# A change to a kernel

A Trainium2 kernel in raw Bass. Each change is traced through the code before it is run; then its result is given, and at the end why.

## The inputs

From the reference program:

~~~python
kernel_name = 'mk_perceiver_d2_seqx_r8_18cf1c'
~~~

The reference program's inputs, by name, type and shape:

~~~text
x: float32 [1, 64, 256]
ctx_512: float32 [1, 6272, 64]
L0_xattn_Wq: float32 [256, 256]
L0_xattn_Wkv_expand: float32 [512, 64]
L0_xattn_Wout: float32 [256, 256]
L0_attn_gamma: float32 [256]
L0_attn_beta: float32 [256]
L0_attn_W_in: float32 [1024, 256]
L0_attn_W_out: float32 [256, 512]
L0_attn_dt: float32 [512]
L0_ffn_Wg: float32 [8, 256, 256]
L0_ffn_Wu: float32 [8, 256, 256]
L0_ffn_Wd: float32 [8, 256, 256]
L0_ffn_Ga: float32 [2, 256, 64]
L0_ffn_Gb: float32 [2, 64, 256]
L0_ffn_Ua: float32 [2, 256, 64]
L0_ffn_Ub: float32 [2, 64, 256]
L0_ffn_Da: float32 [2, 256, 64]
L0_ffn_Db: float32 [2, 64, 256]
L0_ffn_Wr: float32 [256, 8]
L0_ffn_temperature: float32 [1]
L1_xattn_Wq: float32 [2048, 256]
L1_xattn_w_kc_q: float32 [16, 128, 192]
L1_xattn_w_kc_kv: float32 [16, 128, 64]
L1_xattn_W_qr: float32 [16, 192, 64]
L1_xattn_W_kr: float32 [16, 64, 64]
L1_xattn_Wo: float32 [256, 2048]
L1_attn_W_attn: float32 [256, 768]
L1_attn_b_attn: float32 [768]
L1_attn_W_proj: float32 [256, 256]
L1_attn_b_proj: float32 [256]
L1_ffn_router_w: float32 [32, 256]
L1_ffn_w_gate: float32 [32, 256, 96]
L1_ffn_w_up: float32 [32, 256, 96]
L1_ffn_w_down: float32 [32, 96, 256]
~~~

## The kernel

This version passes the check below. Parts that the changes do not touch are left out, as marked.

~~~python
from contextlib import ExitStack
import math
import numpy as np
import concourse.bass as bass
from concourse import mybir
F32 = mybir.dt.float32
F32R = mybir.dt.float32r
BF16 = mybir.dt.bfloat16
ALU = mybir.AluOpType
ACT = mybir.ActivationFunctionType
AX = mybir.AxisListType.X
P = 128
S = 64
D = 256
DC = D // P
EPS = 1e-5
FMAX = float(np.finfo(np.float32).max)
A_HD, A_NH = 16, 16
B_INNER = 512
C_E, C_F, C_R, C_LORA = 8, 256, 64, 2
GOLDEN_CENTER = 1.0 / math.e
GOLDEN_LOWER = 0.5 - math.log(4.0 / 3.0)
GOLDEN_UPPER = 0.5
CTX, L = 6272, 64
NT = CTX // P
X_H, X_K, X_CQ, X_R = 16, 128, 192, 64
X_HALF = X_CQ // 2
E_HD, E_NH = 8, 32
F_E, F_K, F_I = 32, 8, 96
GRP = 2
GH = X_H // GRP
GQ = GH * S
QT = GQ // P
BODY = 7
NPASS = NT // BODY
KEYS_FIRST = 8
KGROUPS = -(-NT // 4)
CHUNK = BODY * P
HALF = CHUNK // 2
HALVES = ((0, 4), (4, BODY))
F_STEPS = F_E // 4
BANK = 512
C_ID, C_CAUS, C_ADDA, C_ADDE, C_PAR, C_BLKA, C_BLKE, C_ROPE, C_ONE, C_NH = (
    0, 128, 192, 256, 320, 322, 330, 346, 602, 666)
C_N = 672
def constants():
    c = np.zeros((P, C_N), np.float32)
# ... lines 48 to 66 left out
def rope(length, dim, each=2):
    inv = (1.0 / np.float32(10000.0) ** (np.arange(0, dim, 2, dtype=np.float32) / np.float32(dim)))
    f = np.arange(length, dtype=np.float32)[:, None] * inv.astype(np.float32)[None, :]
    return (np.repeat(np.sin(f), each, axis=-1).astype(np.float32),
            np.repeat(np.cos(f), each, axis=-1).astype(np.float32))
SLOT = (0, 1, 2, 0, 1, 2, 1)
SLOT_AGE = (4, 2, 4, 3, 3, 3, 2)
SPLIT = (0, 1, 2, 3, 0, 1, 2)
SPLIT_AGE = (3, 3, 3, 7, 4, 4, 4)
C_PAIR = (1, 2, 3, 0)
QK_BANK = (5, 3, 4, 6)
QHK_BANK = (6, 1)
QBIG_BANK = ((2, 4), (0, 3))
Q_BANK = (2, 1)
LAG = 2
MAX_AFTER = (1, 1, 1, 1, 1, 1, 2)
NORMS = ("a", "b", "b2", "c", "d", "e", "f")
W = dict(start=18, a_norm=0, xT=4, a_softmax=3, a_probs=3, a_o=2, a_oT=2, b_norm=10, b_gate=4, keys=3,
         max=6, max_row=4, den=5, e_norm=13, e_softmax=26, e_probs=5, e_o=2, e_oT=2, f_norm=12)
LOADS = dict(x=1, cst=1, actx=2, awkv=1, awq=1, awo=1, b=3, bw=2, lora=1, cgu=1, cdown=1, ctx=1,
             rope=1, wr=2, wo=2, wq=1, kcq=1, fwr=1, ebias=2, ew=2, fgu=1, fdown=1)
def build(nc, dram, out):
    with ExitStack() as ctx:
        base = -(-nc.sbuf_base // 64) * 64
        width = (nc.sbuf_usable_end - base) // 4 - 16
        ctx.enter_context(nc.sbuf_tensor("arena", [P, width], F32))
        def at(name, col, shape, dtype=F32):
            assert col + math.prod(shape[1:]) <= width, name
            return nc.alloc_sbuf_tensor_at(name, shape, dtype, offset=base + 4 * col)
# ... lines 96 to 105 left out
        VEC = R10 + C_N + 3 * D + 2 * P
        WORK = VEC + 512
        l0_gu = at("l0_gu", R1, [P, DC, C_E, 2 * C_F])
        l0_down = at("l0_down", R1 + 8192, [P, DC, C_E, D])
# ... lines 110 to 117 left out
        x_kckv = at("x_kckv", R2 + 7168, [P, X_H, L])
        l1_down = at("l1_down", R2, [F_I, F_E, D])
        x_wo = at("x_wo", R3, [P, X_H, D])
# ... lines 121 to 131 left out
        keys = at("keys", R5, [P, CTX], F32R)
# ... lines 133 to 142 left out
        q_hh = at("q_hh", R7 + 3328, [P, X_H * S], F32R)
# ... lines 144 to 150 left out
        c_midT = at("c_midT", R8 + 1024, [P, 4, 2, P])
# ... lines 152 to 156 left out
        key_max = at("key_max", R9 + 2560, [P, QT, 2 * NPASS])
# ... lines 158 to 163 left out
        nrm = at("nrm", R10 + C_N + D, [S, D])
        nrm2 = at("nrm2", R10 + C_N + 2 * D, [S, D])
        xT = at("xT", R10 + C_N + 3 * D, [P, DC, 2, S])
# ... lines 167 to 180 left out
        def cols(w, rows=P):
            used[0] += w
            assert used[0] <= 512
            return vec[0:rows, used[0] - w:used[0]]
# ... lines 185 to 199 left out
        ps = ctx.enter_context(nc.psum_tensor("ps", [P, 8 * BANK], F32))
        def bank(b, n=BANK, start=0, rows=slice(0, P)):
            return ps[rows, b * BANK + start:b * BANK + start + n]
        sems = {}
        def ev(name):
            if name not in sems:
                sems[name] = ctx.enter_context(nc.semaphore(name))
            return sems[name]
        def loaded(eng, name):
            eng.wait_ge(ev("ld_" + name), 16 * LOADS[name])
        steps = {"dve": 0}
        def link(eng, ins):
            steps["dve"] += 1
            ins.then_inc(ev("dve_step"), 1)
            eng.wait_ge(ev("dve_step"), steps["dve"])
# ... lines 215 to 221 left out
        def _(sp):
            def load(name, dst, src):
                sp.dma_start(dst, src).then_inc(ev("ld_" + name), 16)
            load("x", res[:, :], dram["x"])
            load("cst", cst[:, :], dram["cst"])
# ... lines 227 to 250 left out
            load("ebias", e_bp[:, :], dram["e_bp"].partition_broadcast(S))
            sp.wait_ge(ev("q_low"), GRP)
            sp.wait_ge(ev("wo_fold_psum"), X_H // 2)
            load("ew", e_w[:, :, :], dram["e_w"])
            load("ew", e_wp[:, :, :], dram["e_wp"])
# ... lines 256 to 260 left out
        @block.gpsimd
        def _(pool):
            def norm_scale(t):
                pool.wait_ge(ev("variance"), 1 + NORMS.index(t))
                pool.tensor_tensor(rstd, var_eps, cst[0:S, C_NH:C_NH + 1], ALU.pow).then_inc(ev("rstd"), 1)
            loaded(pool, "cst")
            norm_scale("a")
            norm_scale("b")
            norm_scale("b2")
            norm_scale("c")
            loaded(pool, "ctx")
            loaded(pool, "rope")
            half = L // 2
            pairs = ctx_sb[:, :, :].rearrange("p t (f e) -> p t f e", e=2)
            sin, cos = rope_sb[:, 0, :, :], rope_sb[:, 1, :, :]
            pool.tensor_tensor(kv[:, :, :].rearrange("p t (f e) -> p t f e", e=2), pairs,
                               cos.unsqueeze(3).broadcast_to([P, NT, half, 2]), ALU.mult).then_inc(ev("rope_cos"), 1)
            for a, b in ((0, half), (half, 0)):
                pool.tensor_tensor(
                    turned[:, :, a:a + half].rearrange("p t (f e) -> p t f e", e=2),
                    ctx_sb[:, :, b:b + half].rearrange("p t (f e) -> p t f e", e=2),
                    sin[:, :, a // 2:a // 2 + half // 2].unsqueeze(3).broadcast_to([P, NT, half // 2, 2]),
                    ALU.mult).then_inc(ev("rope_sin"), 1)
            pool.wait_ge(ev("rope_cos"), 1)
            pool.wait_ge(ev("rope_sin"), 2)
            pool.tensor_tensor(kv[:, :, 0:half], kv[:, :, 0:half], turned[:, :, 0:half],
                               ALU.subtract).then_inc(ev("roped"), 1)
            pool.tensor_tensor(kv[:, :, half:L], kv[:, :, half:L], turned[:, :, half:L],
                               ALU.add).then_inc(ev("roped"), 1)
            norm_scale("d")
            def stage_kv(g, i, half):
                a, b = HALVES[half]
                n = i * 2 + (g * 2 * NPASS + half)
                src = kv[:, bass.ds(i * BODY + a, b - a), :] if not isinstance(i, int) else \
                    kv[:, i * BODY + a:i * BODY + b, :]
                free = i * BODY + (g * NT - (BODY - b))
                if not isinstance(free, int) or free > 0:
                    pool.wait_ge(ev("weighted"), free)
                pool.tensor_copy(st_kv[:, a:b, :], src).then_inc(ev("kv_staging"), 1)
                pool.tensor_copy(st_kvh[:, a:b, 0:L], src).then_inc(ev("kv_staging"), 1)
                pool.wait_ge(ev("kv_staging"), 2 * n + 2)
                pool.tensor_tensor(st_kvl[:, a:b, 0:L], st_kv[:, a:b, :], st_kvh[:, a:b, 0:L].bitcast(F32),
# ... lines 303 to 315 left out
        def _(act):
            def softmax_exp(t):
                sc = att[t]["sc"]
                act.wait_ge(ev(t + "_shifted"), 1)
                act.activation(sc[:, :, :], sc[:, :, :], ACT.Exp).then_inc(ev(t + "_exp"), 1)
            def probs_turned(t):
                pairs = att[t]["nh"] // 2
                act.wait_ge(ev(t + "_probsT_psum"), 1)
                act.activation(att[t]["pt"][:, :, :], bank(6, pairs * P).rearrange("p (j q) -> p j q", j=pairs),
                               ACT.Copy).then_inc(ev(t + "_probsT"), 1)
            act.wait_ge(ev("dt_min"), 1)
            act.activation(dt_e, dt_col, ACT.Exp, bias=dt_min, scale=-1.0).then_inc(ev("dt_exp"), 1)
# ... lines 328 to 332 left out
            for n in range(4):
# ... lines 334 to 337 left out
                act.activation(x_qk[:, n // 2, 8 * (n % 2):8 * (n % 2) + 8, :],
                               bank(QK_BANK[n], rows=slice(0, X_HALF)).rearrange("p (h d) -> p h d", h=8),
                               ACT.Copy).then_inc(ev("qk_fold"), 1)
            act.wait_ge(ev("c_logits"), 1)
            act.wait_ge(ev("temp_inv"), 1)
            act.activation(inh, bank(1, C_E), ACT.Sigmoid, scale=temp_inv).then_inc(ev("c_inh"), 1)
            act.preload_act_table(ACT.Exp)
            act.wait_ge(ev("c_dist"), 1)
            act.activation(w_zone, dist, ACT.Exp, scale=-1.0 / 0.1).then_inc(ev("c_exp"), 1)
            act.activation(fallback[:, 0:C_E], dist, ACT.Exp, scale=-1.0 / 0.3).then_inc(ev("c_exp"), 1)
            act.preload_act_table(ACT.Silu)
            act.wait_ge(ev("lora_psum"), 8)
            for j in range(C_E // 2):
                act.wait_ge(ev("c_gu"), j + 1)
                act.activation(c_mid[:, j, :], bank(2 + j, C_F), ACT.Silu).then_inc(ev("c_silu"), 1)
            act.preload_act_table(ACT.Exp)
            def keys_high(n):
                w = min(4, NT - 4 * n) * P
                act.wait_ge(ev("keysT"), n + 1)
                act.activation(keys[0:L, n * BANK:n * BANK + w], bank(n % 2, w, rows=slice(0, L)),
                               ACT.Copy).then_inc(ev("keys_high"), 1)
            for n in range(2):
                keys_high(n)
            for n in range(2):
                act.wait_ge(ev("c_midT_psum"), n + 1)
                act.activation(c_midT[:, 2 * n:2 * n + 2, :, :],
                               bank(2 + n).rearrange("p (j f q) -> p j f q", j=2, f=2),
                               ACT.Copy).then_inc(ev("c_midT"), 1)
            for n in range(2, KGROUPS):
                keys_high(n)
                if n - 2 < X_H // 2:
                    act.wait_ge(ev("wo_fold_psum"), n - 1)
                    act.activation(x_wo[0:L, 2 * (n - 2):2 * (n - 2) + 2, :],
                                   bank(2 + n % 2, rows=slice(0, L)).rearrange("p (h d) -> p h d", h=2),
                                   ACT.Copy).then_inc(ev("wo_fold"), 1)
            for n in range(2):
                act.wait_ge(ev("qhk_psum"), n + 1)
                act.activation(qhk[:, 8 * n:8 * n + 8, :], bank(QHK_BANK[n]).rearrange("p (h s) -> p h s", h=8),
                               ACT.Copy).then_inc(ev("qhk"), 1)
            for g in range(GRP):
                q, at_q = bank(Q_BANK[g], GQ, rows=slice(0, L)), slice(g * GQ, (g + 1) * GQ)
                act.wait_ge(ev("q_psum"), g + 1)
                act.activation(q_hh[0:L, at_q], q, ACT.Copy).then_inc(ev("q_high"), 1)
                act.activation(q_hh[L:2 * L, at_q], q, ACT.Copy).then_inc(ev("q_high"), 1)
            for g in range(GRP):
                def exps(i):
                    for j in range(BODY):
                        t = i * BODY + (g * NT + j)
                        scores = bank(1 + SLOT[j], GQ)
                        act.wait_ge(ev("scores"), t + 1)
                        if not (isinstance(t, int) and t < SPLIT_AGE[j]):
                            act.wait_ge(ev("weighted"), t + (1 - SPLIT_AGE[j]))
                        act.activation(probs_h[:, SPLIT[j], :], scores, ACT.Exp).then_inc(ev("probs_high"), 1)
                        if not (isinstance(t, int) and t < SLOT_AGE[j]):
                            act.wait_ge(ev("probs_low"), t + (1 - SLOT_AGE[j]))
                        act.activation(probs[:, SLOT[j], :], scores, ACT.Exp).then_inc(ev("probs"), 1)
# ... lines 394 to 396 left out
                act.wait_ge(ev("weighted"), (g + 1) * NT)
                act.activation(ctx_un[:, g, :], bank(4 * g, GQ, rows=slice(0, L + 1)),
                               ACT.Copy).then_inc(ev("ctx_un"), 1)
            softmax_exp("e")
            probs_turned("e")
# ... lines 402 to 412 left out
        def _(dve):
            def norm(t, src, dst):
                link(dve, dve.bn_stats(stats, src))
                link(dve, dve.bn_aggr(mean_var, stats))
                dve.tensor_scalar(var_eps, mean_var[:, 1:2], EPS, None, ALU.add).then_inc(ev("variance"), 1)
                dve.wait_ge(ev("rstd"), 1 + NORMS.index(t))
                dve.tensor_scalar(dst, src, mean_var[:, 0:1], rstd, ALU.subtract,
                                  ALU.mult).then_inc(ev("norm"), 1)
            def turned_twice(t, b=0):
                dve.wait_ge(ev(t + "_xT_psum"), 1)
                src = bank(b, 2 * S).rearrange("p (c s) -> p c s", c=DC).unsqueeze(2)
                dve.tensor_copy(xT[:, :, :, :], src.broadcast_to([P, DC, 2, S])).then_inc(ev(t + "_xT"), 1)
            def head_blocks(t):
                a = att[t]
# ... lines 427 to 446 left out
            def queries(t):
                dve.wait_ge(ev(t + "_q_psum"), 1)
                if t == "e":
                    for c in range(DC):
                        dve.tensor_scalar(qT[:, c, :], bank(3, S, c * S), e_bias[:, c:c + 1], None,
                                          ALU.add).then_inc(ev(t + "_q"), 1)
                else:
                    dve.tensor_copy(qT, bank(3, DC * S).rearrange("p (c s) -> p c s", c=DC)).then_inc(ev(t + "_q"), 1)
# ... lines 455 to 458 left out
                def mask(col):
                    return cst[:, col:col + S].unsqueeze(1).broadcast_to([P, nh, S])
                def each(v):
                    return v[:, 0:nh].unsqueeze(2).broadcast_to([P, nh, S])
# ... lines 463 to 465 left out
                link(dve, dve.tensor_tensor(sc[:, :, :], sc[:, :, :], mask(a["add"]), ALU.add))
# ... lines 467 to 479 left out
            def add_halves(done, count, b, last):
                dve.wait_ge(ev(done), count)
                link(dve, dve.tensor_tensor(res[:, :], bank(b, D, rows=slice(0, S)), res[:, :], ALU.add))
                ins = dve.tensor_tensor(res[:, :], bank(b, D, rows=slice(S, 2 * S)), res[:, :], ALU.add)
                if last:
                    ins.then_inc(ev("result"), 1)
                else:
                    link(dve, ins)
# ... lines 488 to 494 left out
            loaded(dve, "b")
            dve.tensor_reduce(dt_min, dt_row[:, :], AX, ALU.min).then_inc(ev("dt_min"), 1)
            dve.reciprocal(temp_inv, temp).then_inc(ev("temp_inv"), 1)
            softmax("a")
# ... lines 499 to 508 left out
            for c in range(DC):
                dve.tensor_scalar(xT[:, c, 0, :], bank(0, S, c * S), gamma[:, c:c + 1], beta[:, c:c + 1],
                                  ALU.mult, ALU.add).then_inc(ev("b_xT"), 1)
            proj = bank(1, 8 * S).rearrange("p (c s) -> p c s", c=8)
            dve.wait_ge(ev("b_proj"), 1)
            dve.tensor_scalar(b_clip[:, :, :], proj, -15.0, 15.0, ALU.max, ALU.min).then_inc(ev("b_clipped"), 1)
            link(dve, dve.tensor_tensor(b_z[:, :, :], proj[:, 0:4, :],
                                        dt_w.unsqueeze(2).broadcast_to([P, 4, S]), ALU.mult))
# ... lines 517 to 528 left out
            for e in range(C_LORA):
                for d in range(DC):
                    dve.wait_ge(ev("lora_psum"), 1 + e * DC + d)
                    dve.tensor_tensor(l0_gu[:, d, e, :], bank(2 + e * DC + d), l0_gu[:, d, e, :],
                                      ALU.add).then_inc(ev("lora_in"), 1)
            dve.wait_ge(ev("c_inh"), 1)
            dve.tensor_scalar(zone, inh, GOLDEN_LOWER, None, ALU.is_ge).then_inc(ev("c_zone"), 1)
            link(dve, dve.tensor_scalar(dist, inh, GOLDEN_CENTER, None, ALU.subtract))
            dve.scalar_tensor_tensor(dist, dist, -1.0, dist, ALU.mult, ALU.max).then_inc(ev("c_dist"), 1)
            dve.wait_ge(ev("c_zone"), 1)
            link(dve, dve.scalar_tensor_tensor(zone, inh, GOLDEN_UPPER, zone, ALU.is_le, ALU.mult))
# ... lines 540 to 542 left out
            link(dve, dve.scalar_tensor_tensor(w_zone, w_zone, 1.0, zone, ALU.mult, ALU.mult, accum_out=w_sum))
            link(dve, dve.max(top, fallback))
            link(dve, dve.tensor_scalar(no_expert, w_sum, 1e-8, None, ALU.is_lt))
            link(dve, dve.tensor_copy(taken[:, 0:2], top[:, 0:2]))
            link(dve, dve.match_replace(left, taken, fallback, -2.0))
            link(dve, dve.scalar_tensor_tensor(left[:, 0:C_E], left[:, 0:C_E], -1.5, fallback[:, 0:C_E],
                                               ALU.is_lt, ALU.mult, accum_out=w_sum))
            link(dve, dve.tensor_scalar(w_sum, w_sum, 1e-8, None, ALU.max))
            link(dve, dve.reciprocal(w_sum, w_sum))
            link(dve, dve.tensor_scalar(left[:, 0:C_E], left[:, 0:C_E], w_sum, no_expert, ALU.mult, ALU.mult))
            link(dve, dve.tensor_scalar(no_expert, no_expert, -1.0, 1.0, ALU.mult, ALU.add))
            link(dve, dve.scalar_tensor_tensor(w_zone, w_zone, no_expert, left[:, 0:C_E], ALU.mult, ALU.add,
                                               accum_out=w_sum))
            link(dve, dve.tensor_scalar(w_sum, w_sum, 1e-8, None, ALU.max))
            link(dve, dve.reciprocal(w_sum, w_sum))
            for half in range(2):
                r = slice(half * S, half * S + S)
                link(dve, dve.tensor_scalar(w_c[r, :], w_zone.rearrange("p (j e) -> p e j", e=2)[r, half, :], w_sum[r, :], None, ALU.mult))
            for j in range(C_E // 2):
                dve.wait_ge(ev("c_silu"), j + 1)
                dve.scalar_tensor_tensor(c_mid[:, j, :], c_mid[:, j, :], w_c[:, C_PAIR[j]:C_PAIR[j] + 1], bank(2 + j, C_F, C_F),
                                         ALU.mult, ALU.mult).then_inc(ev("c_mid"), 1)
            def keys_low(n):
                w = min(4, NT - 4 * n) * P
                dve.wait_ge(ev("keys_high"), n + 1)
                dve.tensor_tensor(keys[L:2 * L, n * BANK:n * BANK + w], bank(n % 2, w, rows=slice(0, L)),
                                  keys[0:L, n * BANK:n * BANK + w].bitcast(F32),
                                  ALU.subtract).then_inc(ev("keys_low"), 1)
            for n in range(KEYS_FIRST):
                keys_low(n)
            loaded(dve, "cdown")
            for e in range(C_LORA):
                for d in range(DC):
                    dve.wait_ge(ev("lora_psum"), 5 + e * DC + d)
                    dve.tensor_tensor(l0_down[:, d, e, :], bank(6 + e, D, d * D), l0_down[:, d, e, :],
                                      ALU.add).then_inc(ev("lora_in"), 1)
            add_halves("c_sum", 1, 4, False)
            norm("d", res[:, :], nrm[:, :])
            for n in range(KEYS_FIRST, KGROUPS):
                keys_low(n)
            turned_twice("d", 5)
            for n in range(2):
                hs = slice(8 * n, 8 * n + 8)
                def tab(k):
                    return rope_q[:, k, :].unsqueeze(1).broadcast_to([X_HALF, 8, S])
                lo, hi = (bank(b, rows=slice(0, X_HALF)).rearrange("p (h s) -> p h s", h=8) for b in QBIG_BANK[n])
                dve.wait_ge(ev("qbig_psum"), n + 1)
                dve.tensor_tensor(q_lo[:, hs, :], lo, tab(0), ALU.mult).then_inc(ev("q_rot"), 1)
                dve.tensor_tensor(q_hi[:, hs, :], hi, tab(1), ALU.mult).then_inc(ev("q_rot"), 1)
                dve.tensor_tensor(q_hi_sin[:, hs, :], hi, tab(2), ALU.mult).then_inc(ev("q_rot"), 1)
# ... lines 593 to 596 left out
                dve.tensor_tensor(q_hi[:, hs, :], q_hi[:, hs, :], q_lo_sin[:, hs, :],
                                  ALU.add).then_inc(ev("q_roped"), 1)
            def queries_low(g):
                at_q = slice(g * GQ, (g + 1) * GQ)
                dve.wait_ge(ev("q_high"), 2 * (g + 1))
                dve.tensor_tensor(q_lm[0:L, at_q], bank(Q_BANK[g], GQ, rows=slice(0, L)),
                                  q_hh[0:L, at_q].bitcast(F32), ALU.subtract).then_inc(ev("q_low"), 1)
            queries_low(0)
            dve.memset(st_h1[L:L + 1, :].bitcast(F32), 1.0).then_inc(ev("st_ones"), 1)
            def stage(g, i, half):
                a, b = HALVES[half]
                src = bass.ds(i * CHUNK + a * P, (b - a) * P) if not isinstance(i, int) else \
                    slice(i * CHUNK + a * P, i * CHUNK + b * P)
                free = i * BODY + (g * NT - (BODY - b))
                if not isinstance(free, int) or free > 0:
                    dve.wait_ge(ev("scores"), free)
                dve.tensor_copy(st_hl[:, a * P:b * P], keys[:, src].bitcast(F32)).then_inc(ev("staged"), 1)
                dve.tensor_copy(st_h1[0:L, a * P:b * P], keys[0:L, src].bitcast(F32)).then_inc(ev("staged"), 1)
            def maximum(g, i, m):
                n = i * 2 * QT + (g * 2 * QT * NPASS + m)
                j, k = m // 2, m % 2
                dst = key_max[:, j, bass.ds(i * 2 + k, 1)] if not isinstance(i, int) else \
                    key_max[:, j, 2 * i + k:2 * i + k + 1]
                dve.wait_ge(ev("max_scores"), n + 1)
                dve.tensor_reduce(dst, bank(4 + m % 4, HALF), AX, ALU.max).then_inc(ev("key_max"), 1)
            def low(g, i, j):
                t = i * BODY + (g * NT + j)
                dve.wait_ge(ev("probs"), t + 1)
                dve.tensor_tensor(probs_l[:, SPLIT[j], :], probs[:, SLOT[j], :],
                                  probs_h[:, SPLIT[j], :].bitcast(F32), ALU.subtract).then_inc(ev("probs_low"), 1)
            def shift(g):
                dve.wait_ge(ev("key_max"), (g + 1) * 2 * QT * NPASS)
                dve.tensor_reduce(q_max[:, :], key_max[:, :, :], AX, ALU.max).then_inc(ev("q_max"), 1)
                dve.wait_ge(ev("q_max_row"), g + 1)
                dve.tensor_scalar(q_lm[L:L + 1, g * GQ:(g + 1) * GQ], bank(5, GQ, rows=slice(L, L + 1)), -1.0,
                                  None, ALU.mult).then_inc(ev("q_shift"), 1)
            for m in range(2 * QT):
                maximum(0, 0, m)
            queries_low(1)
            with dve.Fori(1, NPASS) as i:
                for m in range(2 * QT):
                    maximum(0, i, m)
            stage(0, 0, 0)
            shift(0)
            for g in range(GRP):
                def turn(i):
                    m = 0
                    for j in range(BODY):
                        if j == 1:
                            stage(g, i, 1)
                        if j == 5 and not (isinstance(i, int) and i == NPASS - 1):
                            stage(g, i + 1, 0)
                        low(g, i, j)
                        if g + 1 < GRP:
                            for _ in range(MAX_AFTER[j]):
                                maximum(g + 1, i, m)
                                m += 1
# ... lines 654 to 709 left out
        def _(pe):
            def keep_warm(n, b):
                for _ in range(n):
                    pe.matmul(bank(b), warm_data[:, :], warm_data[:, :].unsqueeze(1).broadcast_to([P, BANK // P, P]),
                              start=True, stop=True)
            def turn_x(t, src, norm, b=0, warm=(0, 7)):
                pe.wait_ge(ev("norm"), 1 + NORMS.index(norm))
                for c in range(DC):
                    ins = pe.transpose(bank(b, S, c * S), src[:, c * P:(c + 1) * P], ident[0:S, 0:S])
                ins.then_inc(ev(t + "_xT_psum"), 1)
                keep_warm(*warm)
            def small_attention(t):
                a = att[t]
                nh, hd, pt = a["nh"], a["hd"], a["pt"]
                pairs = nh // 2
                pe.wait_ge(ev(t + "_q"), DC if t == "e" else 1)
                for c in range(DC):
                    pe.wait_ge(ev(t + "_kbd"), c + 1)
# ... lines 728 to 760 left out
            def fold_keys(n):
                half, hh = n // 2, n % 2
                r = slice(hh * S, hh * S + S)
                loaded(pe, "wr")
                for h in range(8):
                    ins = pe.matmul(bank(QK_BANK[n], L, h * L, rows=slice(0, X_HALF)),
                                    x_wqr[r, h, half * X_HALF:(half + 1) * X_HALF], x_wkr[r, h, :],
                                    start=True, stop=True)
                ins.then_inc(ev("qk_fold_psum"), 1)
# ... lines 770 to 777 left out
            pe.matmul(bank(2, D), a_ctx[:, :, :].rearrange("p e s -> p (e s)"), a_wkv[:, D:2 * D],
                      start=True, stop=True).then_inc(ev("a_v_psum"), 1)
            loaded(pe, "cst")
            keep_warm(W["a_norm"], 7)
# ... lines 782 to 810 left out
            for e in range(C_LORA):
                r = slice(e * C_R, (e + 1) * C_R)
                for d in range(DC):
                    for k in range(2):
                        ins = pe.matmul(bank(2 + e * DC + d, C_F, k * C_F),
                                        lora[r, 2 * k, d * P:(d + 1) * P], lora[r, 2 * k + 1, :],
                                        start=True, stop=True)
                    ins.then_inc(ev("lora_psum"), 1)
            for e in range(C_LORA):
                r = slice(e * C_R, (e + 1) * C_R)
                for d in range(DC):
                    pe.matmul(bank(6 + e, D, d * D), lora[r, 4, d * P:(d + 1) * P], lora[r, 5, :],
                              start=True, stop=True).then_inc(ev("lora_psum"), 1)
            turn_x("c", nrm, "c")
            pe.wait_ge(ev("c_xT"), 1)
            for d in range(DC):
                ins = pe.matmul(bank(1, C_E), xT[:, d, :, :].rearrange("p e s -> p (e s)"), c_wr[:, d, :],
                                start=(d == 0), stop=(d == DC - 1))
            ins.then_inc(ev("c_logits"), 1)
            for j in range(C_E // 2):
                pe.wait_ge(ev("lora_in"), j + 1)
                for d in range(DC):
                    for e in range(2):
                        ins = pe.matmul(bank(2 + j, rows=slice(e * S, e * S + S)), xT[:, d, 0, :],
                                        l0_gu[:, d, 2 * C_PAIR[j] + e, :], start=(d == 0), stop=(d == DC - 1))
                ins.then_inc(ev("c_gu"), 1)
            def turn_keys(n):
                if n >= 2:
                    pe.wait_ge(ev("keys_low"), n - 1)
                for t in range(4 * n, min(4 * n + 4, NT)):
                    ins = pe.transpose(bank(n % 2, P, (t % 4) * P, rows=slice(0, L)), kv[:, t, :], ident)
                ins.then_inc(ev("keysT"), 1)
            pe.wait_ge(ev("roped"), 2)
            pe.wait_ge(ev("c_inh"), 1)
            for n in range(2):
                turn_keys(n)
            for n in range(2):
                pe.wait_ge(ev("c_mid"), 2 * n + 2)
                for j in range(2 * n, 2 * n + 2):
                    for f in range(2):
                        ins = pe.transpose(bank(2 + n, P, (j % 2) * 2 * P + f * P), c_mid[:, j, f * P:(f + 1) * P],
                                           ident)
                ins.then_inc(ev("c_midT_psum"), 1)
            def fold_output(n):
                loaded(pe, "wo")
                pe.wait_ge(ev("c_midT"), 2)
                if n >= 2:
                    pe.wait_ge(ev("wo_fold"), n - 1)
                for h in range(2):
                    ins = pe.matmul(bank(2 + n % 2, D, h * D, rows=slice(0, L)), x_kckv[:, 2 * n + h, :],
                                    x_wo[:, 2 * n + h, :], start=True, stop=True)
                ins.then_inc(ev("wo_fold_psum"), 1)
            for n in range(2, KEYS_FIRST):
                turn_keys(n)
                fold_output(n - 2)
            pe.wait_ge(ev("lora_in"), 8)
            for j in range(C_E // 2):
                pe.wait_ge(ev("c_midT"), j // 2 + 1)
                for f in range(2):
                    for e in range(2):
                        ins = pe.matmul(bank(4, D, rows=slice(e * S, e * S + S)), c_midT[:, j, f, e * S:e * S + S],
                                        l0_down[:, f, 2 * C_PAIR[j] + e, :], start=(j + f == 0),
                                        stop=(j == C_E // 2 - 1 and f == 1))
            ins.then_inc(ev("c_sum"), 1)
            for n in range(KEYS_FIRST, KGROUPS):
                turn_keys(n)
                if n - 2 < X_H // 2:
                    fold_output(n - 2)
                else:
                    keep_warm(W["keys"], 7)
            turn_x("d", nrm, "d", 5, warm=(W["xT"], 7))
            loaded(pe, "wq")
            pe.wait_ge(ev("d_xT"), 1)
            for h in range(X_H):
                for d in range(DC):
                    ins = pe.matmul(bank(QHK_BANK[h // 8], S, (h % 8) * S), x_wq[:, d, h * X_K:(h + 1) * X_K],
                                    xT[:, d, 0, :], start=(d == 0), stop=(d == DC - 1))
                if h % 8 == 7:
                    ins.then_inc(ev("qhk_psum"), 1)
            loaded(pe, "kcq")
            pe.wait_ge(ev("keys_low"), KGROUPS)
            pe.wait_ge(ev("wo_fold"), X_H // 2)
            for h in range(X_H):
                if h % 8 == 0:
                    pe.wait_ge(ev("qhk"), h // 8 + 1)
                for half in range(2):
                    ins = pe.matmul(bank(QBIG_BANK[h // 8][half], S, (h % 8) * S, rows=slice(0, X_HALF)),
                                    x_kcq[:, h, half * X_HALF:(half + 1) * X_HALF], qhk[:, h, :],
                                    start=True, stop=True)
                if h % 8 == 7:
                    ins.then_inc(ev("qbig_psum"), 1)
            def last_queries(g):
                pe.wait_ge(ev("q_roped"), 2 * (g + 1))
                for h in range(g * GH, (g + 1) * GH):
                    for half, q in ((0, q_lo), (1, q_hi)):
                        ins = pe.matmul(bank(Q_BANK[g], S, (h % GH) * S, rows=slice(0, L)), x_qk[:, half, h, :],
                                        q[:, h, :], start=(half == 0), stop=(half == 1))
                ins.then_inc(ev("q_psum"), 1)
            last_queries(0)
            def max_scores(g, i, m):
                n = i * 2 * QT + (g * 2 * QT * NPASS + m)
                j, k = m // 2, m % 2
                if not isinstance(n, int) or n >= 4:
                    pe.wait_ge(ev("key_max"), n - 3)
                src = bass.ds(i * CHUNK + k * HALF, HALF) if not isinstance(i, int) else \
                    slice(i * CHUNK + k * HALF, i * CHUNK + (k + 1) * HALF)
                pe.matmul(bank(4 + m % 4, HALF), q_hh[:, g * GQ + j * P:g * GQ + (j + 1) * P], keys[:, src],
                          start=True, stop=True).then_inc(ev("max_scores"), 1)
            def max_row(g):
                pe.wait_ge(ev("q_max"), g + 1)
                for j in range(QT):
                    ins = pe.matmul(bank(5, P, j * P, rows=slice(L, L + 1)), q_max[:, j:j + 1], ident,
                                    start=True, stop=True)
                ins.then_inc(ev("q_max_row"), 1)
            pe.wait_ge(ev("q_high"), 2)
            for m in range(4):
                max_scores(0, 0, m)
            last_queries(1)
            for m in range(4, 2 * QT):
                max_scores(0, 0, m)
            with pe.Fori(1, NPASS) as i:
                for m in range(2 * QT):
                    max_scores(0, i, m)
            keep_warm(W["max"], 0)
            max_row(0)
            keep_warm(W["max_row"], 0)
            pe.wait_ge(ev("q_low"), GRP)
            for g in range(GRP):
                at_q = slice(g * GQ, (g + 1) * GQ)
                def weight(t, j, first, last):
                    acc, p_h, p_l = bank(4 * g, GQ, rows=slice(0, L + 1)), probs_h[:, SPLIT[j], :], probs_l[:, SPLIT[j], :]
                    pe.wait_ge(ev("probs_high"), t + 1)
                    pe.matmul(acc, st_kvh[:, j, :], p_h, start=first, stop=False)
                    pe.matmul(acc, st_kvl[:, j, :], p_h, start=False, stop=False)
                    pe.wait_ge(ev("probs_low"), t + 1)
                    pe.matmul(acc, st_kvh[:, j, :], p_l, start=False, stop=last).then_inc(ev("weighted"), 1)
                def passes(i):
                    first = isinstance(i, int) and i == 0
                    m = 0
                    for j in range(BODY):
                        t = i * BODY + (g * NT + j)
                        if j in (0, 4):
                            pe.wait_ge(ev("staged"), i * 4 + (g * 4 * NPASS + (2 if j == 0 else 4)))
                        if not (isinstance(t, int) and t < SLOT_AGE[j]):
                            pe.wait_ge(ev("probs"), t + (1 - SLOT_AGE[j]))
                        sc = bank(1 + SLOT[j], GQ)
                        pe.matmul(sc, st_hl[:, j * P:(j + 1) * P], q_hh[:, at_q], start=True, stop=False)
                        pe.matmul(sc, st_h1[0:L + 1, j * P:(j + 1) * P], q_lm[0:L + 1, at_q], start=False,
                                  stop=True).then_inc(ev("scores"), 1)
                        if not (first and j < LAG):
                            if (j - LAG) % BODY in (0, 4):
                                pe.wait_ge(ev("kv_staged"), i * 2 + (g * 2 * NPASS + (1 if j == LAG else 2)))
                            weight(t - LAG, (j - LAG) % BODY, first and j == LAG, False)
                        if g + 1 < GRP:
# ... lines 965 to 976 left out
                if g + 1 < GRP:
                    max_row(g + 1)
            pe.wait_ge(ev("ctx_un"), GRP)
            one = cst[L:L + 1, C_ONE:C_ONE + 1]
            for n in range(GRP * QT):
# ... lines 982 to 985 left out
            for g in range(GRP):
                pe.wait_ge(ev("den_diag"), g + 1)
                pe.matmul(bank(2 + g, GQ, rows=slice(0, L)), cst[:, C_ONE:C_ONE + L],
                          den_diag[:, :, :].rearrange("p j q -> p (j q)"), start=True,
                          stop=True).then_inc(ev("den_row"), 1)
            for g in range(GRP):
                pe.wait_ge(ev("ctx_n"), g + 1)
# ... lines 993 to 1022 left out
            def gate_up(u):
                if u >= 2:
                    pe.wait_ge(ev("f_mid"), 2 * u - 2)
                for j in range(2):
                    for d in range(DC):
                        for e in range(2):
                            ins = pe.matmul(bank(2 + u % 2, 2 * F_I, j * 2 * F_I, rows=slice(e * S, e * S + S)),
                                            xT[:, d, 0, :], l1_gu[:, d, 4 * u + 2 * j + e, :],
                                            start=(d == 0), stop=(d == DC - 1))
                ins.then_inc(ev("f_gu"), 1)
            def turn_mid(u):
                if u >= 2:
                    pe.wait_ge(ev("f_midT"), u - 1)
                for j in range(2):
                    pe.wait_ge(ev("f_mid"), 2 * u + j + 1)
                    ins = pe.transpose(bank(6 + u % 2, P, j * P, rows=slice(0, F_I)), f_mid[:, u % 2, j, :], ident)
                ins.then_inc(ev("f_midT_psum"), 1)
            def down(u):
                pe.wait_ge(ev("f_midT"), u + 1)
                for j in range(2):
                    for e in range(2):
                        ins = pe.matmul(bank(0, D, rows=slice(e * S, e * S + S)), f_midT[:, u % 2, j, e * S:e * S + S],
                                        l1_down[:, 4 * u + 2 * j + e, :], start=(u + j == 0),
                                        stop=(u == F_STEPS - 1 and j == 1))
                ins.then_inc(ev("f_down"), 1)
# ... lines 1048 to 1055 left out
def kernel(**inputs):
# ... lines 1057 to 1059 left out
    def rows(w):
        return w.reshape((w.shape[0] // P, P) + w.shape[1:]).swapaxes(0, 1)
    def halves(w):
        n = w.shape[0] // 2
        return w.reshape(2, n, *w.shape[1:]).transpose(0, 2, 1, 3).reshape(2 * w.shape[1], n, w.shape[2])
# ... lines 1065 to 1102 left out
    dram = {k: nc.dram_tensor(k, v.shape, F32, kind="ExternalInput").ap() for k, v in data.items()}
    out = nc.dram_tensor("out", (S, D), F32, kind="ExternalOutput").ap()
# ... lines 1105 to 1108 left out
~~~

## The check

Each version is built for the chip and then run in the instruction-level simulator with its race detector on. The run must end, and the outputs must be finite and agree with the reference within bounds. A version can fail by a data race, a semaphore race, a deadlock, NaN or inf, wrong values, a read of memory that it has not written, or a refusal by the build. The simulator fills memory that was never written with NaN and refuses most reads of bytes that still belong to an earlier tile.

## Change 1, to the kernel above

~~~diff
--- before.py
+++ after.py
@@ -33,8 +33,9 @@
 QT = GQ // P
 BODY = 7
 NPASS = NT // BODY
-KEYS_FIRST = 8
 KGROUPS = -(-NT // 4)
+KEYS_FIRST = 6
+KEYS_HALF = 9
 CHUNK = BODY * P
 HALF = CHUNK // 2
 HALVES = ((0, 4), (4, BODY))
@@ -75,14 +76,15 @@
 SPLIT_AGE = (3, 3, 3, 7, 4, 4, 4)
 C_PAIR = (1, 2, 3, 0)
 QK_BANK = (5, 3, 4, 6)
-QHK_BANK = (6, 1)
-QBIG_BANK = ((2, 4), (0, 3))
-Q_BANK = (2, 1)
+QHK_BANK = (6, 7)
+QBIG_BANK = ((2, 3), (4, 5))
+Q_BANK = (2, 3)
+MAX_BANK = (6, 7, 4, 5)
 LAG = 2
 MAX_AFTER = (1, 1, 1, 1, 1, 1, 2)
 NORMS = ("a", "b", "b2", "c", "d", "e", "f")
-W = dict(start=18, a_norm=0, xT=4, a_softmax=3, a_probs=3, a_o=2, a_oT=2, b_norm=10, b_gate=4, keys=3,
-         max=6, max_row=4, den=5, e_norm=13, e_softmax=26, e_probs=5, e_o=2, e_oT=2, f_norm=12)
+W = dict(start=11, a_norm=0, xT=4, d_xT=8, a_softmax=3, a_probs=3, a_o=2, a_oT=2, b_norm=10, b_gate=4,
+         max=7, q_rope=6, q_high=6, d_norm=10, max_row=4, den=5, e_norm=13, e_softmax=26, e_probs=5, e_o=2, e_oT=2, f_norm=12)
 LOADS = dict(x=1, cst=1, actx=2, awkv=1, awq=1, awo=1, b=3, bw=2, lora=1, cgu=1, cdown=1, ctx=1,
              rope=1, wr=2, wo=2, wq=1, kcq=1, fwr=1, ebias=2, ew=2, fgu=1, fdown=1)
 def build(nc, dram, out):
@@ -267,7 +269,6 @@
             norm_scale("a")
             norm_scale("b")
             norm_scale("b2")
-            norm_scale("c")
             loaded(pool, "ctx")
             loaded(pool, "rope")
             half = L // 2
@@ -281,6 +282,8 @@
                     ctx_sb[:, :, b:b + half].rearrange("p t (f e) -> p t f e", e=2),
                     sin[:, :, a // 2:a // 2 + half // 2].unsqueeze(3).broadcast_to([P, NT, half // 2, 2]),
                     ALU.mult).then_inc(ev("rope_sin"), 1)
+                if a == 0:
+                    norm_scale("c")
             pool.wait_ge(ev("rope_cos"), 1)
             pool.wait_ge(ev("rope_sin"), 2)
             pool.tensor_tensor(kv[:, :, 0:half], kv[:, :, 0:half], turned[:, :, 0:half],
@@ -357,20 +360,16 @@
                 act.activation(keys[0:L, n * BANK:n * BANK + w], bank(n % 2, w, rows=slice(0, L)),
                                ACT.Copy).then_inc(ev("keys_high"), 1)
             for n in range(2):
-                keys_high(n)
-            for n in range(2):
                 act.wait_ge(ev("c_midT_psum"), n + 1)
                 act.activation(c_midT[:, 2 * n:2 * n + 2, :, :],
                                bank(2 + n).rearrange("p (j f q) -> p j f q", j=2, f=2),
                                ACT.Copy).then_inc(ev("c_midT"), 1)
-            for n in range(2, KGROUPS):
+            for n in range(KEYS_HALF):
                 keys_high(n)
-                if n - 2 < X_H // 2:
-                    act.wait_ge(ev("wo_fold_psum"), n - 1)
-                    act.activation(x_wo[0:L, 2 * (n - 2):2 * (n - 2) + 2, :],
-                                   bank(2 + n % 2, rows=slice(0, L)).rearrange("p (h d) -> p h d", h=2),
-                                   ACT.Copy).then_inc(ev("wo_fold"), 1)
             for n in range(2):
+                if n == 1:
+                    for k in range(KEYS_HALF, KGROUPS):
+                        keys_high(k)
                 act.wait_ge(ev("qhk_psum"), n + 1)
                 act.activation(qhk[:, 8 * n:8 * n + 8, :], bank(QHK_BANK[n]).rearrange("p (h s) -> p h s", h=8),
                                ACT.Copy).then_inc(ev("qhk"), 1)
@@ -379,6 +378,11 @@
                 act.wait_ge(ev("q_psum"), g + 1)
                 act.activation(q_hh[0:L, at_q], q, ACT.Copy).then_inc(ev("q_high"), 1)
                 act.activation(q_hh[L:2 * L, at_q], q, ACT.Copy).then_inc(ev("q_high"), 1)
+            for n in range(X_H // 2):
+                act.wait_ge(ev("wo_fold_psum"), n + 1)
+                act.activation(x_wo[0:L, 2 * n:2 * n + 2, :],
+                               bank(n % 2, rows=slice(0, L)).rearrange("p (h d) -> p h d", h=2),
+                               ACT.Copy).then_inc(ev("wo_fold"), 1)
             for g in range(GRP):
                 def exps(i):
                     for j in range(BODY):
@@ -558,6 +562,12 @@
             for half in range(2):
                 r = slice(half * S, half * S + S)
                 link(dve, dve.tensor_scalar(w_c[r, :], w_zone.rearrange("p (j e) -> p e j", e=2)[r, half, :], w_sum[r, :], None, ALU.mult))
+            loaded(dve, "cdown")
+            for e in range(C_LORA):
+                for d in range(DC):
+                    dve.wait_ge(ev("lora_psum"), 5 + e * DC + d)
+                    dve.tensor_tensor(l0_down[:, d, e, :], bank(6 + e, D, d * D), l0_down[:, d, e, :],
+                                      ALU.add).then_inc(ev("lora_in"), 1)
             for j in range(C_E // 2):
                 dve.wait_ge(ev("c_silu"), j + 1)
                 dve.scalar_tensor_tensor(c_mid[:, j, :], c_mid[:, j, :], w_c[:, C_PAIR[j]:C_PAIR[j] + 1], bank(2 + j, C_F, C_F),
@@ -568,19 +578,15 @@
                 dve.tensor_tensor(keys[L:2 * L, n * BANK:n * BANK + w], bank(n % 2, w, rows=slice(0, L)),
                                   keys[0:L, n * BANK:n * BANK + w].bitcast(F32),
                                   ALU.subtract).then_inc(ev("keys_low"), 1)
-            for n in range(KEYS_FIRST):
+            for n in range(2):
                 keys_low(n)
-            loaded(dve, "cdown")
-            for e in range(C_LORA):
-                for d in range(DC):
-                    dve.wait_ge(ev("lora_psum"), 5 + e * DC + d)
-                    dve.tensor_tensor(l0_down[:, d, e, :], bank(6 + e, D, d * D), l0_down[:, d, e, :],
-                                      ALU.add).then_inc(ev("lora_in"), 1)
             add_halves("c_sum", 1, 4, False)
             norm("d", res[:, :], nrm[:, :])
+            for n in range(2, KEYS_FIRST):
+                keys_low(n)
+            turned_twice("d", 5)
             for n in range(KEYS_FIRST, KGROUPS):
                 keys_low(n)
-            turned_twice("d", 5)
             for n in range(2):
                 hs = slice(8 * n, 8 * n + 8)
                 def tab(k):
@@ -618,7 +624,7 @@
                 dst = key_max[:, j, bass.ds(i * 2 + k, 1)] if not isinstance(i, int) else \
                     key_max[:, j, 2 * i + k:2 * i + k + 1]
                 dve.wait_ge(ev("max_scores"), n + 1)
-                dve.tensor_reduce(dst, bank(4 + m % 4, HALF), AX, ALU.max).then_inc(ev("key_max"), 1)
+                dve.tensor_reduce(dst, bank(MAX_BANK[m % 4], HALF), AX, ALU.max).then_inc(ev("key_max"), 1)
             def low(g, i, j):
                 t = i * BODY + (g * NT + j)
                 dve.wait_ge(ev("probs"), t + 1)
@@ -840,10 +846,6 @@
                 for t in range(4 * n, min(4 * n + 4, NT)):
                     ins = pe.transpose(bank(n % 2, P, (t % 4) * P, rows=slice(0, L)), kv[:, t, :], ident)
                 ins.then_inc(ev("keysT"), 1)
-            pe.wait_ge(ev("roped"), 2)
-            pe.wait_ge(ev("c_inh"), 1)
-            for n in range(2):
-                turn_keys(n)
             for n in range(2):
                 pe.wait_ge(ev("c_mid"), 2 * n + 2)
                 for j in range(2 * n, 2 * n + 2):
@@ -851,18 +853,9 @@
                         ins = pe.transpose(bank(2 + n, P, (j % 2) * 2 * P + f * P), c_mid[:, j, f * P:(f + 1) * P],
                                            ident)
                 ins.then_inc(ev("c_midT_psum"), 1)
-            def fold_output(n):
-                loaded(pe, "wo")
-                pe.wait_ge(ev("c_midT"), 2)
-                if n >= 2:
-                    pe.wait_ge(ev("wo_fold"), n - 1)
-                for h in range(2):
-                    ins = pe.matmul(bank(2 + n % 2, D, h * D, rows=slice(0, L)), x_kckv[:, 2 * n + h, :],
-                                    x_wo[:, 2 * n + h, :], start=True, stop=True)
-                ins.then_inc(ev("wo_fold_psum"), 1)
-            for n in range(2, KEYS_FIRST):
+            pe.wait_ge(ev("roped"), 2)
+            for n in range(2):
                 turn_keys(n)
-                fold_output(n - 2)
             pe.wait_ge(ev("lora_in"), 8)
             for j in range(C_E // 2):
                 pe.wait_ge(ev("c_midT"), j // 2 + 1)
@@ -872,13 +865,11 @@
                                         l0_down[:, f, 2 * C_PAIR[j] + e, :], start=(j + f == 0),
                                         stop=(j == C_E // 2 - 1 and f == 1))
             ins.then_inc(ev("c_sum"), 1)
-            for n in range(KEYS_FIRST, KGROUPS):
+            for n in range(2, KEYS_FIRST):
                 turn_keys(n)
-                if n - 2 < X_H // 2:
-                    fold_output(n - 2)
-                else:
-                    keep_warm(W["keys"], 7)
-            turn_x("d", nrm, "d", 5, warm=(W["xT"], 7))
+                if n == 3:
+                    keep_warm(W["d_norm"], 6)
+            turn_x("d", nrm, "d", 5, warm=(W["d_xT"], 7))
             loaded(pe, "wq")
             pe.wait_ge(ev("d_xT"), 1)
             for h in range(X_H):
@@ -887,9 +878,9 @@
                                     xT[:, d, 0, :], start=(d == 0), stop=(d == DC - 1))
                 if h % 8 == 7:
                     ins.then_inc(ev("qhk_psum"), 1)
+                if h % 2 and h // 2 < KGROUPS - KEYS_FIRST:
+                    turn_keys(KEYS_FIRST + h // 2)
             loaded(pe, "kcq")
-            pe.wait_ge(ev("keys_low"), KGROUPS)
-            pe.wait_ge(ev("wo_fold"), X_H // 2)
             for h in range(X_H):
                 if h % 8 == 0:
                     pe.wait_ge(ev("qhk"), h // 8 + 1)
@@ -906,7 +897,9 @@
                         ins = pe.matmul(bank(Q_BANK[g], S, (h % GH) * S, rows=slice(0, L)), x_qk[:, half, h, :],
                                         q[:, h, :], start=(half == 0), stop=(half == 1))
                 ins.then_inc(ev("q_psum"), 1)
+            keep_warm(W["q_rope"], 6)
             last_queries(0)
+            keep_warm(W["q_high"], 6)
             def max_scores(g, i, m):
                 n = i * 2 * QT + (g * 2 * QT * NPASS + m)
                 j, k = m // 2, m % 2
@@ -914,7 +907,7 @@
                     pe.wait_ge(ev("key_max"), n - 3)
                 src = bass.ds(i * CHUNK + k * HALF, HALF) if not isinstance(i, int) else \
                     slice(i * CHUNK + k * HALF, i * CHUNK + (k + 1) * HALF)
-                pe.matmul(bank(4 + m % 4, HALF), q_hh[:, g * GQ + j * P:g * GQ + (j + 1) * P], keys[:, src],
+                pe.matmul(bank(MAX_BANK[m % 4], HALF), q_hh[:, g * GQ + j * P:g * GQ + (j + 1) * P], keys[:, src],
                           start=True, stop=True).then_inc(ev("max_scores"), 1)
             def max_row(g):
                 pe.wait_ge(ev("q_max"), g + 1)
@@ -922,19 +915,29 @@
                     ins = pe.matmul(bank(5, P, j * P, rows=slice(L, L + 1)), q_max[:, j:j + 1], ident,
                                     start=True, stop=True)
                 ins.then_inc(ev("q_max_row"), 1)
+            pe.wait_ge(ev("keys_low"), KGROUPS)
             pe.wait_ge(ev("q_high"), 2)
-            for m in range(4):
+            for m in range(2):
                 max_scores(0, 0, m)
             last_queries(1)
-            for m in range(4, 2 * QT):
-                max_scores(0, 0, m)
+            loaded(pe, "wo")
+            for n in range(X_H // 2):
+                if n >= 2:
+                    pe.wait_ge(ev("wo_fold"), n - 1)
+                for h in range(2 * n, 2 * n + 2):
+                    ins = pe.matmul(bank(n % 2, D, (h % 2) * D, rows=slice(0, L)), x_kckv[:, h, :],
+                                    x_wo[:, h, :], start=True, stop=True)
+                ins.then_inc(ev("wo_fold_psum"), 1)
+                if 2 + n < 2 * QT:
+                    max_scores(0, 0, 2 + n)
             with pe.Fori(1, NPASS) as i:
                 for m in range(2 * QT):
                     max_scores(0, i, m)
-            keep_warm(W["max"], 0)
+            pe.wait_ge(ev("wo_fold"), X_H // 2)
+            pe.wait_ge(ev("q_low"), GRP)
+            keep_warm(W["max"], 1)
             max_row(0)
-            keep_warm(W["max_row"], 0)
-            pe.wait_ge(ev("q_low"), GRP)
+            keep_warm(W["max_row"], 1)
             for g in range(GRP):
                 at_q = slice(g * GQ, (g + 1) * GQ)
                 def weight(t, j, first, last):
~~~

### Trace

1. The hunks, in order.
 - Constants: KEYS_FIRST 8 to 6, new KEYS_HALF 9; QHK_BANK, QBIG_BANK and Q_BANK renumbered; new MAX_BANK; new and changed W entries, `keys` dropped.
 - Pool: `norm_scale("c")` moves behind the cosine multiply and the first sine multiply.
 - ACT: c_midT copies go before the keys copies; keys 9..12 go between the two qhk copies; the wo_fold copies go after q_high and use banks 0/1.
 - DVE: the l0_down additions move before c_mid; keys_low is split as 2, 4 and 7 around norm d and `turned_twice("d")`; maximum uses MAX_BANK.
 - PE: turn_keys 0,1 follow the c_midT transposes; the c_inh wait goes; fold_output goes; turn_keys 6..12 are interleaved with qhk; two waits before qbig are removed; warm matmuls are added; the folds sit among max_scores; the q_low wait moves up.

2. Constants. NT = 49, KGROUPS = 13, QT = 4, 2*QT = 8, HALF = 448. KEYS_FIRST is used only after its definition. The printed uses of `W["keys"]` are removed, and `d_xT`, `d_norm`, `q_rope` and `q_high` exist.

3. Pool. Order of rstd increments stays a, b, b2, c, d, so `1 + NORMS.index(t)` still matches. Can the Pool stall before norm c? It needs `loaded(pool, "ctx")` and "rope". Those loads are in SP lines left out, so an SP wait on something after norm c cannot be excluded. The Pool multiply into kv and the first into turned also formerly followed variance 4; now they follow only variance 3 and the loads. Whether kv or turned overlays a late b-stage buffer is in layout lines left out. This stays open without evidence for a fault.

4. l0_down additions. `loaded(dve, "cdown")` now precedes c_mid; lora_psum 5..8 come from PE matmuls issued before `turn_x("c")`, so they need no c_mid. lora_in goes 4 (gu) to 8 (down) in the same order; `pe.wait_ge(ev("lora_in"), j + 1)` for c_gu still counts only the gu ones, and 8 guards c_sum. The cdown load's own SP gate is not printed.

5. Removed `c_inh` wait. turn_keys(1) writes bank 1, which ACT reads for inh. PE has passed c_mid >= 4; that follows c_silu, which ACT issues behind its c_inh activation and later waits, and DVE waited on c_inh itself. The ordering is kept. Bank 0 was read by the c xT copy, waited through c_xT.

6. c_midT. The transposes write banks 2 and 3 after c_mid 2 and 4. ACT takes c_midT first and then keys_high(0), matching PE. c_sum waits for c_midT 1 and 2 and writes bank 4, whose gu product was read before c_mid 4.

7. Keys, first trips. PE posts keysT 1,2, then c_sum. DVE does keys_low(0),(1), then add_halves and norm d. turn_keys(2) needs keys_low 1, (3) needs 2, (4) needs 3, which is keys_low(2) after norm d. Norm d needs rstd 5; Pool reaches it after roped, with no PE dependency. No cycle there. The warm matmuls at n==3 write bank 6 after lora_in 8, so its reader has finished. turn_keys(5) waits 4, which DVE supplies before `turned_twice("d")`.

8. d transpose. Bank 5 held c_gu j=3, read before c_mid 4. The warm bank 7 was read by the additions within lora_in 8. DVE reaches turned_twice after keys_low(5), whose keysT 6 PE has posted. d_xT then releases qhk.

9. Interleave. h=1,3,5,7,9,11,13 give turn_keys 6..12; h=15 gives 7 < 7, false. turn_keys(6) waits keys_low 5, already met; (8) waits 7, from keys_high(6), before ACT blocks. qhk_psum is posted at h=7 before turn_keys(9), so ACT, after keys_high(8), copies bank 6 and goes on to 9..12. turn_keys(10) waits 9, using keys_high(8). turn_keys(12) waits 11, using keys_high(10), which ACT runs before waiting for qhk_psum 2. All complete. Bank reuse waits for keys_low(n-2), which follows keys_high(n-2). Each qhk head closes its d=0,1 group before a transpose, and in another bank, so no open group is cleared.

10. qbig with fewer waits. Banks 2,3 were last read by c_midT copies (waited 2); bank 4 by add_halves, ordered by norm >= 5; bank 5 by turned_twice, ordered by d_xT. None is bank 0 or 1, so the removed keys_low and wo_fold waits guarded nothing still at risk there. Does x_kcq overlap the still-live x_kckv? x_wq has 4096 columns and x_kcq 3072, together 7168, equal to the x_kckv offset in R2, but their placements are unprinted. No conflict is visible.

11. Queries. The warm matmuls into bank 6 follow qhk >= 2. last_queries(0) writes bank 2 after q_roped 2; last_queries(1) writes bank 3 after q_roped 4, the n=0 hi bank. ACT and queries_low use the same table.

12. Max scores. `pe.wait_ge(ev("keys_low"), KGROUPS)` and q_high 2 cover both halves of keys and q_hh for g=0. m=0 and 1 use banks 6 and 7, read by qhk copies already waited. m=2 and 3 use banks 4 and 5 after last_queries(1) waited for q_roped 4, so n=1 qbig reads are done. m=4 waits key_max 1 and reuses bank 6; n-3 releases the bank of n-4 exactly.

13. Folds. n=0,1 write banks 0,1 after keys_low 13; n=2 waits wo_fold 1, n=7 waits 6. ACT reaches the copies after q_psum 2, posted before the folds. max indices 2..7 come with n=0..5. DVE runs maxima 0..7, then queries_low(1), which needs q_high 4, already independent of later PE work. In the loop i=1,m=4 waits key_max 9, supplied after queries_low(1). No cycle. Each x_wo pair is overwritten only after its fold matmul.

14. Main loop entry. wo_fold 8 and q_low 2 precede warm bank 1, max_row bank 5, accumulator bank 0 and score banks 1..3. max_row(0) follows q_max 1, hence every maximum. MAX_BANK for g=1 stays in 4..7. Bank 5 is now hit at m=3, later than the former m=1; the shift read's wait is in passes or the lines after it, left out. Accumulator bank 4 for g=1 follows max_row(1), which follows q_max 2.

15. SP. The ew load waits q_low 2 and wo_fold_psum 8; neither depends on ew, and x_kckv remains protected although the folds are later. ACT's exps start after all wo_fold copies; PE's first scores do not require those exps.

16. Forecast. Every printed bank handover and counter closes. The riskiest new access is the Pool's early write of kv and turned before norm c, whose overlay and load gates are unprinted; a fault there would be a race or a deadlock. Among printed accesses the riskiest is the fold into banks 0/1, closed by `pe.wait_ge(ev("keys_low"), KGROUPS)`. A pass is expected.

Verdict before the run: it passes the check (chance of passing: 77 in 100).

### Result

The version passed the check.

## Why change 1 passed

A near version failed with a data race:

~~~text
PsumBankConflict: PSUM bank conflict (core 0): PE WRITE(ps) and the earlier Activation READ(ps) both use PSUM bank 1, partitions 0-31, and nothing orders them: the earlier instruction is Activation instruction #45 and engine PE is only synchronized with Activation instructions through #43.
Prior Instruction I-398 : ACT Activation wait:S[wo_fold_psum]>=8 out=[dt.float32@x_wo_61_set+3584:[[4096, 64], [1, 512]]] in=[dt.float32@ps_set+512:[[4096, 64], [1, 512]], 0, 1, 0] func=ActivationFunctionType.Copy  update:S[wo_fold]++1
[cut]
~~~

From that version to this one:

~~~diff
--- before.py
+++ after.py
@@ -84,6 +84,6 @@
 MAX_AFTER = (1, 1, 1, 1, 1, 1, 2)
 NORMS = ("a", "b", "b2", "c", "d", "e", "f")
-W = dict(start=11, a_norm=0, xT=4, a_softmax=3, a_probs=3, a_o=2, a_oT=2, b_norm=10, b_gate=4,
-         max=6, max_row=4, den=5, e_norm=13, e_softmax=26, e_probs=5, e_o=2, e_oT=2, f_norm=12)
+W = dict(start=11, a_norm=0, xT=4, d_xT=8, a_softmax=3, a_probs=3, a_o=2, a_oT=2, b_norm=10, b_gate=4,
+         max=7, q_rope=6, q_high=6, d_norm=10, max_row=4, den=5, e_norm=13, e_softmax=26, e_probs=5, e_o=2, e_oT=2, f_norm=12)
 LOADS = dict(x=1, cst=1, actx=2, awkv=1, awq=1, awo=1, b=3, bw=2, lora=1, cgu=1, cdown=1, ctx=1,
              rope=1, wr=2, wo=2, wq=1, kcq=1, fwr=1, ebias=2, ew=2, fgu=1, fdown=1)
@@ -868,5 +868,7 @@
             for n in range(2, KEYS_FIRST):
                 turn_keys(n)
-            turn_x("d", nrm, "d", 5, warm=(W["xT"], 7))
+                if n == 3:
+                    keep_warm(W["d_norm"], 6)
+            turn_x("d", nrm, "d", 5, warm=(W["d_xT"], 7))
             loaded(pe, "wq")
             pe.wait_ge(ev("d_xT"), 1)
@@ -896,5 +898,7 @@
                                         q[:, h, :], start=(half == 0), stop=(half == 1))
                 ins.then_inc(ev("q_psum"), 1)
+            keep_warm(W["q_rope"], 6)
             last_queries(0)
+            keep_warm(W["q_high"], 6)
             def max_scores(g, i, m):
                 n = i * 2 * QT + (g * 2 * QT * NPASS + m)
@@ -930,9 +934,9 @@
                 for m in range(2 * QT):
                     max_scores(0, i, m)
+            pe.wait_ge(ev("wo_fold"), X_H // 2)
+            pe.wait_ge(ev("q_low"), GRP)
             keep_warm(W["max"], 1)
             max_row(0)
             keep_warm(W["max_row"], 1)
-            pe.wait_ge(ev("wo_fold"), X_H // 2)
-            pe.wait_ge(ev("q_low"), GRP)
             for g in range(GRP):
                 at_q = slice(g * GQ, (g + 1) * GQ)
~~~

The easiest place to break is the handover of bank 1 from the output folds to the warm matmuls. ACT copies each fold with `bank(n % 2, rows=slice(0, L))`, so n=7 reads bank 1. PE's last wait inside the fold loop is `pe.wait_ge(ev("wo_fold"), n - 1)`, which at n=7 is 6 and covers only the copies n=0 to 5. The copies n=6 (bank 0) and n=7 (bank 1) are still open. The key_max waits of the Fori do not order them. The line that closes both is `pe.wait_ge(ev("wo_fold"), X_H // 2)`, a wait for 8, placed before `keep_warm(W["max"], 1)`.

The near version has that wait after `keep_warm(W["max_row"], 1)`. Its message names ACT #45, `wait:S[wo_fold_psum]>=8`, reading bank 1, with PE synchronized only through #43. Those are copy n=7 and copy n=5, which matches the count of 6. The PE instruction is not named; it is likely the first warm matmul into bank 1.

The rule comes from the message, and the Trainium skill's PSUM page agrees: two engines on one bank and quadrant must be ordered. The moved `q_low` wait concerns reads of banks 2 and 3, so it does not bear on this pair.

On a chip. No chip run of this version is shown, and a pass in the simulator leaves that open.

The trace in hindsight. The forecast was right. Step 14 decided it, with "wo_fold 8 and q_low 2 precede warm bank 1"; step 13 holds the other half, "n=7 waits 6". Step 16 names the fold writes as the riskiest printed access, while the near run broke one step later, at the warm write into bank 1. Steps 3, 4, 10, 14 and 15 rested partly on left-out layout, SP gates or the shift wait. The pass settles in the simulator the doubts over kv and turned being written before norm c, the ctx, rope and cdown load gates, x_kcq beside x_kckv, and the bank 5 shift read.

To carry over. When filler matmuls or a wait move near the end of a double-buffered PSUM loop, count how many consumer copies the loop's last wait covers. Each of the final two copies needs a wait that covers it (a full-count wait covers both) before the first later write to its bank, filler writes included.
